# A change to a kernel

A Trainium2 kernel in raw Bass for eight cores. Each change is traced through the code before it is run; then its result is given, and at the end why.

## The inputs

From the reference program:

~~~python
kernel_name = 'mk_sandwich_d1_jaxref_1024_c45f63'
def setup_inputs(seed: int = 0):
    np.random.seed(seed)
    _w = jnp.asarray
    def _L0_attn_setup():
        import jax, jax.numpy as jnp
        import numpy as np
        DIM = 1024
        HEADS = 16
        DIM_HEAD = DIM // HEADS
        key = jax.random.key(seed)
        k_x, k_qkv, k_out_w, k_out_b = jax.random.split(key, 4)
        x = jax.random.normal(k_x, (2, 2048, DIM), dtype=jnp.float32)
        w_qkv = jax.random.normal(k_qkv, (3 * DIM, DIM), dtype=jnp.float32) * (1.0 / np.sqrt(DIM))
        w_out = jax.random.normal(k_out_w, (DIM, DIM), dtype=jnp.float32) * (1.0 / np.sqrt(DIM))
        b_out = jax.random.normal(k_out_b, (DIM,), dtype=jnp.float32) * 0.01
        return {'x': x, 'w_qkv': w_qkv, 'w_out': w_out, 'b_out': b_out}
    _L0_attn_in = _L0_attn_setup()
    def _L0_ffn_setup():
        import jax, jax.numpy as jnp
        import numpy as np
        D_IN, D_HID = (1024, 4096)
        def _ternary(key, shape):
            return jax.random.randint(key, shape, -1, 2).astype(jnp.float32)
        def _tlin(x, w, s):
            return jnp.einsum('bsi,oi->bso', x, w) * s
        key = jax.random.key(seed)
        ks = jax.random.split(key, 12)
        inv = lambda fan: 1.0 / np.sqrt(fan).astype(np.float32)
        return {'x': jax.random.normal(ks[0], (4, 2048, D_IN), dtype=jnp.float32), 'w1_w': _ternary(ks[1], (D_HID, D_IN)), 'w1_s': jax.random.uniform(ks[2], (D_HID,), dtype=jnp.float32) * inv(D_IN), 'w2_w': _ternary(ks[3], (D_HID, D_IN)), 'w2_s': jax.random.uniform(ks[4], (D_HID,), dtype=jnp.float32) * inv(D_IN), 'h1_w': _ternary(ks[5], (D_HID, D_HID)), 'h1_s': jax.random.uniform(ks[6], (D_HID,), dtype=jnp.float32) * inv(D_HID), 'h2_w': _ternary(ks[7], (D_HID, D_HID)), 'h2_s': jax.random.uniform(ks[8], (D_HID,), dtype=jnp.float32) * inv(D_HID), 'w3_w': _ternary(ks[9], (D_IN, D_HID)), 'w3_s': jax.random.uniform(ks[10], (D_IN,), dtype=jnp.float32) * inv(D_HID)}
    _L0_ffn_in = _L0_ffn_setup()
    _d = {
        "L0_attn_x": _L0_attn_in["x"],
        "L0_attn_w_qkv": _L0_attn_in["w_qkv"],
        "L0_attn_w_out": _L0_attn_in["w_out"],
        "L0_attn_b_out": _L0_attn_in["b_out"],
        "L0_ffn_w1_w": _L0_ffn_in["w1_w"],
        "L0_ffn_w1_s": _L0_ffn_in["w1_s"],
        "L0_ffn_w2_w": _L0_ffn_in["w2_w"],
        "L0_ffn_w2_s": _L0_ffn_in["w2_s"],
        "L0_ffn_h1_w": _L0_ffn_in["h1_w"],
        "L0_ffn_h1_s": _L0_ffn_in["h1_s"],
        "L0_ffn_h2_w": _L0_ffn_in["h2_w"],
        "L0_ffn_h2_s": _L0_ffn_in["h2_s"],
        "L0_ffn_w3_w": _L0_ffn_in["w3_w"],
        "L0_ffn_w3_s": _L0_ffn_in["w3_s"],
    }
    _x0 = _d["L0_attn_x"]
    _d["L0_attn_x"] = jax.random.normal(jax.random.fold_in(jax.random.key(seed), 1), (8, 4096, 1024), dtype=_x0.dtype)
    del _x0
    return _d
~~~

## The kernel

This version passes the check below. Parts that the changes do not touch are left out, as marked.

~~~python
import numpy as np
from contextlib import ExitStack
import concourse.bass as bass
import concourse.mybir as mybir
from concourse.bass_utils import run_bass_kernel_spmd
F32 = mybir.dt.float32
BF16 = mybir.dt.bfloat16
AF = mybir.ActivationFunctionType
ALU = mybir.AluOpType
D = 1024
FF = 4096
KD = D // 128
KF = FF // 128
NCORES = 8
EPS = 1e-5
# ... lines 16 to 23 stand in the diff
          [M_H1 + (1880 * i) // (127 - U_W) for i in range(128 - U_W)]
DN_AFTER = 8
E_AFTER = 12
PV_LAST = UNIT_AT[127] + 12
DN_LAST = PV_LAST + 16
OP_T = 61
# ... lines 30 to 35 stand in the diff
    nc = bass.Bass("TRN2", target_bir_lowering=False)
    x_f = nc.dram_tensor("x_f", [D, T], F32, kind="ExternalInput").ap()
    wqkv_s = nc.dram_tensor("wqkv_s", [3 * KD, 128, D], F32, kind="ExternalInput").ap()
    wall_s = nc.dram_tensor("wall_s", [NCH, 128, 4096], F32, kind="ExternalInput").ap()
    bout_s = nc.dram_tensor("bout_s", [128, KD], F32, kind="ExternalInput").ap()
    s1_v = nc.dram_tensor("s1_v", [128, KF], F32, kind="ExternalInput").ap()
    s2_v = nc.dram_tensor("s2_v", [128, KF], F32, kind="ExternalInput").ap()
    h1s_v = nc.dram_tensor("h1s_v", [128, KF], F32, kind="ExternalInput").ap()
    h2s_v = nc.dram_tensor("h2s_v", [128, KF], F32, kind="ExternalInput").ap()
    w3s_v = nc.dram_tensor("w3s_v", [128, KD], F32, kind="ExternalInput").ap()
    out_f = nc.dram_tensor("out_f", [D, T], F32, kind="ExternalOutput").ap()
    q_sc = nc.dram_tensor("q_sc", [KD, 128, T], BF16, kind="Internal").ap()
    ln_sc = nc.dram_tensor("ln_sc", [KD, 128, T], BF16, kind="Internal").ap()
    k_sc = nc.dram_tensor("k_sc", [KD, 128, T], BF16, kind="Internal").ap()
    v_sc = nc.dram_tensor("v_sc", [KD, 128, T], BF16, kind="Internal").ap()
    x1_sc = nc.dram_tensor("x1_sc", [KD, 128, T], F32, kind="Internal").ap()
    wall_b = nc.dram_tensor("wall_b", [NCH, 128, 4096], BF16, kind="Internal").ap()
# ... lines 53 to 61 left out
    with ExitStack() as octx:
        def sem(name):
            return octx.enter_context(nc.semaphore(name))
        def sbuf(ctx, name, cols, dt):
            return ctx.enter_context(nc.sbuf_tensor(name, [128, cols], dt))
        h0_sb = sbuf(octx, "h0_sb", KF * 512, BF16)
        hx_sb = sbuf(octx, "hx_sb", 2 * KD * 512, F32)
        wq_sb = h0_sb[:, 0:8192]
        lnb = [h0_sb[:, 8192 + 4096 * i:8192 + 4096 * (i + 1)] for i in range(2)]
        qt = [hx_sb.bitcast(BF16)[:, 4096 * i:4096 * (i + 1)] for i in range(2)]
        ones = sbuf(octx, "ones", 128, BF16)
        eps = sbuf(octx, "eps", 1, F32)
        bout_sb = sbuf(octx, "bout_sb", KD, F32)
        s1_sb = sbuf(octx, "s1_sb", KF, F32)
        s2_sb = sbuf(octx, "s2_sb", KF, F32)
        h1s_sb = sbuf(octx, "h1s_sb", KF, F32)
        h2s_sb = sbuf(octx, "h2s_sb", KF, F32)
        w3s_sb = sbuf(octx, "w3s_sb", KD, F32)
        psS = [octx.enter_context(nc.psum_tensor(f"psS{i}", [128, 1024], F32)) for i in range(2)]
        psP = octx.enter_context(nc.psum_tensor("psP", [128, 512], F32))
# ... lines 82 to 88 stand in the diff
            sq_sb = sbuf(ctx1, "sq_sb", KD * 512, BF16)
            kt = [sbuf(ctx1, f"kt{i}", KD * 512, BF16) for i in range(2)]
            vt = [sbuf(ctx1, f"vt{i}", KD * 512, BF16) for i in range(2)]
            m_sb = sbuf(ctx1, "m_sb", 512, F32)
            ms_sb = sbuf(ctx1, "ms_sb", 512, F32)
            va_sb = sbuf(ctx1, "va_sb", 512, F32)
            r_sb = sbuf(ctx1, "r_sb", 512, F32)
            tp = [sbuf(ctx1, f"tp{i}", 512, F32) for i in range(2)]
            wv = wkv_sb[:].rearrange("p (oj x) -> p oj x", x=1024)
            a_wq = [sem("a_wq0"), sem("a_wq1"), sem("a_wk"), sem("a_wv")]
            a_x0 = [sem(f"a_x0_{i}") for i in range(4)]
            a_x = [sem("a_x0"), sem("a_x1")]
            a_stq = sem("a_stq")
            a_stl = [sem("a_stl0"), sem("a_stl1")]
            a_stk = [sem("a_stk0"), sem("a_stk1")]
            a_stv = [sem("a_stv0"), sem("a_stv1")]
            a_sq = sem("a_sq")
# ... lines 106 to 110 left out
            a_v = sem("a_v")
# ... lines 112 to 116 left out
            with nc.Block() as block:
                @block.sync
                def _(e):
# ... lines 120 to 130 left out
                    for j in range(NB):
                        if j + 2 < NB:
# ... lines 133 to 139 left out
                        elif j in Q_BLOCKS[2:]:
# ... lines 141 to 146 left out
                                    in_=kt[j % 2][:].rearrange("p (c t) -> p c t", t=512)
                                    ).then_inc(a_stk[j % 2], 16)
                        e.wait_ge(a_ve, 8 * j + 8)
                        e.dma_start(out=v_3d[:, :, col(j)],
                                    in_=vt[j % 2][:].rearrange("p (c t) -> p c t", t=512)
                                    ).then_inc(a_stv[j % 2], 16)
                    e.wait_ge(d_cst, 96)
                    e.wait_ge(a_stq, 16)
                    e.wait_ge(a_stl[0], 32)
                    e.wait_ge(a_stl[1], 48)
                    for s in (*a_stk, *a_stv):
                        e.wait_ge(s, 16 * (NB // 2))
                @block.gpsimd
                def _(e):
                    e.wait_ge(a_x0[2], 16)
                    for oj in range(24):
                        w = wq_sb if oj < 8 else wkv_sb
# ... lines 164 to 169 stand in the diff
                        x_landed(e, j)
                        e.wait_ge(a_st, 2 * j)
                        e.activation(out=sq_sb[:], in_=xt[j % 2][:], func=AF.Square).then_inc(a_sq, 1)
                    def rstd(j):
                        e.wait_ge(a_ln, lnv(j, 4))
                        e.activation(out=va_sb[:], in_=va_sb[:], func=AF.Ln,
                                     bias=eps[:]).then_inc(a_rs, 1)
                        e.wait_ge(a_rs, 2 * j + 1)
                        e.activation(out=r_sb[:], in_=va_sb[:], func=AF.Exp,
                                     scale=-0.5).then_inc(a_rs, 1)
                    e.wait_ge(v_one, 2)
                    for i in range(4):
                        e.wait_ge(a_x0[i], 16)
                        e.activation(out=sq_sb[:, 1024 * i:1024 * (i + 1)],
                                     in_=xt[0][:, 1024 * i:1024 * (i + 1)],
                                     func=AF.Square).then_inc(a_sq, 1)
                    rstd(0)
                    for j in range(NB):
                        if j + 1 < NB:
                            square(j + 1)
                        for oc in range(0 if j == 0 else 8, 16):
# ... lines 191 to 194 left out
                            e.copy(out=(qt if oc < 8 else kt)[j % 2][:, col(oc % 8)],
                                   in_=psF[n % 3][:]).then_inc(a_qc, 1)
                            if oc == 14 and j + 1 < NB:
                                rstd(j + 1)
                        v4 = vt[j % 2][:].rearrange("p (c t d) -> p c t d", t=4, d=128)
                        for i in range(8):
                            t4, g = i // 2, i % 2
                            e.wait_ge(a_v, 8 * j + i + 1)
# ... lines 203 to 207 left out
                def _(e):
                    e.memset(ones[:], 1.0).then_inc(v_one, 1)
                    e.memset(eps[:], EPS).then_inc(v_one, 1)
                    def ln1(j):
# ... lines 212 to 217 left out
                        else:
                            x_landed(e, j)
                            if j >= 2:
                                e.wait_ge(a_v, 8 * (j - 1))
# ... lines 222 to 247 left out
                    for j in range(NB):
                        ln1(j)
                @block.tensor
                def _(e):
# ... lines 252 to 276 left out
                    for j in range(NB):
                        lb = lnb[j % 2]
                        for oc in range(0 if j == 0 else 8, 16):
# ... lines 280 to 282 left out
                            if j == 0 and oc in (0, 2, 8):
                                e.wait_ge(a_wq[(0, 2, 8).index(oc)], (32, 96, 128)[(0, 2, 8).index(oc)])
                            if n >= 3:
                                e.wait_ge(a_qc, n - 2)
                            for k in range(KD):
                                if oc == (0 if j == 0 else 8):
                                    e.wait_ge(a_ln, lnv(j, 6 + 2 * k))
                                m = e.matmul(psF[n % 3][:], w[:, k * 128:(k + 1) * 128],
                                             lb[:, col(k)], start=(k == 0), stop=(k == KD - 1))
                            m.then_inc(a_qk, 1)
                            if oc == 11 and j + 1 < NB:
# ... lines 294 to 296 left out
                        for i in range(8):
# ... lines 298 to 305 left out
                            m.then_inc(a_v, 1)
        with ExitStack() as ctx2:
# ... lines 308 to 324 left out
            mT, vT, rT = (sbuf(ctx2, n, 512, F32) for n in ("mT", "vT", "rT"))
            tT = [sbuf(ctx2, f"tT{i}", 512, F32) for i in range(2)]
            xr_sb = [sbuf(ctx2, f"xr{i}", 512, F32) for i in range(2)]
            cs_sb = [sbuf(ctx2, f"cs{i}", 512, BF16) for i in range(2)]
            qs_sb = [sbuf(ctx2, f"qs{i}", 512, BF16) for i in range(2)]
            e_sb = [e_all[:, i * 1024:(i + 1) * 1024] for i in range(4)]
            acc_sb = [acc_all[:, i * 1024:(i + 1) * 1024] for i in range(2)]
            af_sb = e_all
            sq_sb = acc_all.bitcast(BF16)
            h1o_sb = hx_sb.bitcast(BF16)
            ffn_sb = hx_sb[:, 0:KD * 512]
            x1_sb = hx_sb[:, KD * 512:2 * KD * 512]
            d_w = [sem(f"d_w{i}") for i in range(NS)]
            d_ws = [sem(f"d_ws{i}") for i in range(NS)]
            d_kv = [sem("d_kv0"), sem("d_kv1")]
            d_xr = [sem("d_xr0"), sem("d_xr1")]
            d_x1c = [sem("d_x1c0"), sem("d_x1c1")]
# ... lines 342 to 348 stand in the diff
            p_s = sem("p_s")
            p_pv = sem("p_pv")
            p_dn = sem("p_dn")
            p_op = sem("p_op")
            p_st3 = sem("p_st3")
            p_st2 = sem("p_st2")
            p_stf = sem("p_stf")
            p_f = sem("p_f")
            c_e = sem("c_e")
            c_r = sem("c_r")
            c_af = sem("c_af")
            c_x = sem("c_x")
            c_rs3 = sem("c_rs3")
            c_rs2 = sem("c_rs2")
            c_rsf = sem("c_rsf")
            c_th = sem("c_th")
            c_g = sem("c_g")
            c_cq = sem("c_cq")
            v_sc2 = sem("v_sc2")
            v_acc = sem("v_acc")
            v_pv = sem("v_pv")
            v_o = sem("v_o")
            v_sq = sem("v_sq")
            v_l3 = sem("v_l3")
            v_l2 = sem("v_l2")
            v_lf = sem("v_lf")
            v_w = sem("v_w")
            v_ff = sem("v_ff")
            def chunks(r):
                out = [] if r == 0 else list(range(C_H1 + OP_T))
                out += [C_WO, C_WO + 1] if r < NB else []
                return out + ([] if r == 0 else list(range(C_H1 + OP_T, C_WO)))
            def first(r):
                return 0 if r == 0 else 2 + NCH * (r - 1)
            def place(r, c):
                return first(r) + chunks(r).index(c)
# ... lines 385 to 391 stand in the diff
                @block.gpsimd
                def _(e):
                    def slot_free(r, c):
                        f = 136 * (r - 1)
                        if c >= C_WO:
                            e.wait_ge(p_op, 8 * r + 4 * (c - C_WO + 1))
                        elif c >= C_W3:
                            e.wait_ge(p_f, f + 128 + c - C_W3 + 1)
                        elif c >= C_H1:
                            e.wait_ge(p_f, f + 64 + c - C_H1 + 1)
                        else:
                            e.wait_ge(p_f, f + 4 * (c + 1))
                    order = [(r, c) for r in range(NB + 1) for c in chunks(r)]
                    stores = [0] * NS
                    def kept(i):
                        return order[i][0] == kept_in(order[i][1])
                    def lq_load(i):
                        e.wait_ge(p_q, 8 * (i - 1))
# ... lines 410 to 425 stand in the diff
                            q_store(5)
                            q_store(6)
                        if i >= NS:
# ... lines 429 to 434 stand in the diff
                            landed(e, i - 1)
                            e.dma_start(out=wall_b[order[i - 1][1]], in_=stg[(i - 1) % NS][:]
                                        ).then_inc(d_ws[(i - 1) % NS], 16)
                            stores[(i - 1) % NS] += 1
                @block.sync
                def _(e):
                    def kv_load(g):
                        pc, a = g % 8, g // 8
                        if g >= 2:
# ... lines 444 to 450 stand in the diff
                        e.wait_ge(d_x1s, 16 * (f + 1))
                        for c in range(KD):
                            if 8 * f + c >= 2:
                                fp, cp = divmod(8 * f + c - 2, 8)
                                e.wait_ge(v_lf, 27 * fp + 3 + 3 * (cp + 1))
                            e.dma_start(out=xr_sb[c % 2][:], in_=x1_sc[c][:, col(f)]
                                        ).then_inc(d_x1c[c % 2], 16)
                        e.wait_ge(v_lf, 27 * (f + 1))
                        e.dma_start(out=out_3d[:, :, col(f)],
                                    in_=ffn_sb.rearrange("p (c t) -> p c t", t=512)).then_inc(d_out, 16)
                    kv_load(0)
                    kv_load(1)
                    for r in range(NB + 1):
                        if r >= 2:
                            last_ln(r - 2)
                        if r == NB:
                            break
                        for pc in range(8):
                            if 8 * r + pc + 2 < 8 * NB:
# ... lines 470 to 479 left out
                    last_ln(NB - 1)
                    e.wait_ge(d_out, 16 * NB)
                @block.scalar
                def _(e):
                    def exps(a, u):
                        for i in range(2):
# ... lines 486 to 488 left out
                            if s >= 4:
# ... lines 490 to 494 left out
                                elif tp < 30:
# ... lines 496 to 500 left out
                    def reciprocal(g):
# ... lines 502 to 504 left out
                        e.activation(out=lnr_sb[:], in_=psF[g % 2][:] if g < 8 else psP[:],
# ... lines 506 to 510 left out
                    def rstd(v, out, n, ready, at, done):
                        e.wait_ge(ready, at)
                        e.activation(out=v[:], in_=v[:], func=AF.Ln, bias=eps[:]).then_inc(done, 1)
                        e.wait_ge(done, 2 * n + 1)
                        e.activation(out=out[:], in_=v[:], func=AF.Exp, scale=-0.5).then_inc(done, 1)
                    def tanh(f, oj):
                        n = 32 * f + oj
                        e.wait_ge(p_f, 136 * f + 2 * oj + 1)
                        if n >= 2:
                            e.wait_ge(v_w, 2 * (n - 2) + 1 + (0 if oj >= 2 else 0))
                        e.activation(out=th_sb[oj % 2][:], in_=psF[(2 * oj) % 3][:], func=AF.Tanh,
                                     scale=s1h_sb[:, oj:oj + 1]).then_inc(c_th, 1)
                    def gelu(f, t):
                        out, scale = (h1o_sb, h1s_sb) if t < KF else (h0_sb, h2s_sb)
                        oj = t % KF
                        e.wait_ge(p_f, 136 * f + 64 + t + 1)
                        if t == 0:
# ... lines 528 to 534 stand in the diff
                                     scale=scale[:, oj:oj + 1]).then_inc(c_g, 1)
                    def copy_square(f, oj):
                        e.wait_ge(v_ff, 8 * f + oj + 1)
                        if 8 * f + oj >= 2:
                            e.wait_ge(p_stf, 8 * f + oj - 1)
                        e.copy(out=cs_sb[oj % 2][:], in_=ffn_sb[:, col(oj)]).then_inc(c_cq, 1)
                        e.activation(out=qs_sb[oj % 2][:], in_=ffn_sb[:, col(oj)],
                                     func=AF.Square).then_inc(c_cq, 1)
# ... lines 543 to 549 stand in the diff
                            e.wait_ge(p_op, 8 * a + oc + 1)
                            e.activation(out=af_sb[:, col(oc)], in_=bank[oc % 2], func=AF.Identity,
                                         bias=bout_sb[:, oc:oc + 1]).then_inc(c_af, 1)
                    def x1_square(a, c):
                        e.wait_ge(v_l3, 27 * a + 3 + 3 * (c + 1))
                        if c == 0:
                            e.wait_ge(p_st3, 2 * (a + 1))
                        e.copy(out=ln2_sb[:, col(c)], in_=x1_sb[:, col(c)]).then_inc(c_x, 1)
                        e.activation(out=sq_sb[:, col(c)], in_=x1_sb[:, col(c)],
                                     func=AF.Square).then_inc(c_x, 1)
                    def last_rstd(f):
                        rstd(vT, rT, f, v_lf, 27 * f + 3, c_rsf)
                    e.wait_ge(v_sc2, 2)
                    for r in range(NB + 1):
                        f = r - 1
                        if r == 0:
                            for u in range(128):
                                exps(0, u)
# ... lines 568 to 589 stand in the diff
                        def attend(m):
                            nonlocal u_next
                            if r >= NB:
                                return
                            while u_next < 128 and UNIT_AT[u_next] < m:
                                if u_next % 16 == 1 and u_next > 1:
                                    reciprocal(8 * r + u_next // 16 - 1)
                                exps(r, u_next)
                                u_next += 1
                        if r >= 2:
                            copy_square(f - 1, 7)
                        for oj in range(KF):
                            attend(16 * oj + 8)
                            tanh(f, oj)
                            if oj == 1 and r >= 2:
                                last_rstd(f - 1)
                        for t in range(0, 2 * KF, 2):
# ... lines 607 to 609 left out
                            if t == OP_T - 3 and r < NB:
                                reciprocal(8 * r + 7)
                                outproj(r)
                            if t == OP_T - 1 and r < NB:
                                rstd(vT, rT, r, v_l3, 27 * r + 3, c_rs3)
                        for oj in range(KD - 1):
                            if r < NB:
                                for c in range(3 * oj, min(3 * oj + 3, KD)):
                                    x1_square(r, c)
                            if oj == 3 and r < NB:
                                rstd(vT, rT, r, v_l2, 19 * r + 3, c_rs2)
                            copy_square(f, oj)
                    copy_square(NB - 1, 7)
                    last_rstd(NB - 1)
                @block.vector
                def _(e):
                    def sums(g, tk):
# ... lines 627 to 634 left out
                        elif 2 <= tk < 30:
# ... lines 636 to 647 left out
                    def even_sums(g, tk):
# ... lines 649 to 651 left out
                        if tk == 2:
                            if g >= 2:
                                e.wait_ge(v_acc, acc_at(g - 1))
                            e.tensor_tensor(out=acc, in0=e_sb[(s - 2) % 4], in1=e_sb[s % 4],
                                            op=ALU.add).then_inc(v_acc, 1)
                        elif tk > 2:
                            e.wait_ge(v_acc, acc_at(g) + tk // 2 - 1)
                            e.tensor_tensor(out=acc, in0=acc, in1=e_sb[s % 4],
                                            op=ALU.add).then_inc(v_acc, 1)
                        if tk == 30:
                            e.wait_ge(v_acc, acc_at(g) + 15)
                            if g >= 1:
                                e.wait_ge(p_dn, g)
                            e.tensor_copy(out=hi_sb[:], in_=acc).then_inc(v_acc, 1)
                            e.wait_ge(v_acc, acc_at(g) + 16)
                            e.tensor_tensor(out=lo_sb[:], in0=acc, in1=hi_sb[:],
                                            op=ALU.subtract).then_inc(v_acc, 1)
# ... lines 669 to 675 stand in the diff
                        for i in range(2):
                            sums(8 * a + u // 16, 2 * (u % 16) + i)
                    def product_out(g):
                        e.wait_ge(p_pv, 32 * (g + 1))
                        if g >= 1:
                            e.wait_ge(v_o, g)
                        e.tensor_copy(out=pvc_sb[:], in_=psP[:]).then_inc(v_pv, 1)
                    def normalize(g):
                        e.wait_ge(c_r, 2 * g + 2)
                        e.wait_ge(v_pv, g + 1)
                        if g >= 8 and g % 8 == 0:
                            e.wait_ge(p_op, 8 * (g // 8))
                        e.tensor_tensor(out=o_sb[:, col(g % 8)], in0=pvc_sb[:], in1=rec_sb[:],
                                        op=ALU.mult).then_inc(v_o, 1)
                    def moments(m, v, tmp, sum_ps, sq_ps, done, base, st, st_at):
                        e.wait_ge(st, st_at)
                        e.tensor_scalar(out=m[:], in0=sum_ps, scalar1=1.0 / D,
# ... lines 693 to 733 left out
                    def last_moments(f):
                        e.wait_ge(v_l2, 19 * min(f + 2, NB))
                        if f >= 1:
                            e.wait_ge(v_lf, 27 * f)
                        moments(mT, vT, tT[0], psF[2][:], psP[:], v_lf, 27 * f, p_stf, 8 * (f + 1))
# ... lines 739 to 758 left out
                    def result_out(f, oj):
                        e.wait_ge(p_f, 136 * f + 128 + oj + 1)
                        e.tensor_scalar(out=ffn_sb[:, col(oj)], in0=psF[oj % 2][:],
                                        scalar1=w3s_sb[:, oj:oj + 1], scalar2=None,
                                        op0=ALU.mult).then_inc(v_ff, 1)
                    e.wait_ge(d_cst, 96)
                    e.tensor_scalar(out=s1h_sb[:], in0=s1_sb[:], scalar1=0.5, scalar2=None,
                                    op0=ALU.mult).then_inc(v_sc2, 1)
                    e.wait_ge(v_sc2, 1)
                    e.tensor_tensor(out=s12_sb[:], in0=s1h_sb[:], in1=s2_sb[:],
                                    op=ALU.mult).then_inc(v_sc2, 1)
                    for r in range(NB + 1):
                        f = r - 1
                        if r == 0:
                            for n in range(8):
                                q_out(n)
                            for u in range(128):
                                if u % 16 == 0 and u:
                                    product_out(u // 16 - 1)
# ... lines 778 to 785 stand in the diff
                            ln3_moments(0)
                            for c in range(KD):
                                ln3(0, c)
                            ln2_moments(0)
                            for c in range(KD):
                                ln2(0, c)
                            continue
                        u_next = 0
                        def attend(m):
                            nonlocal u_next
                            if r >= NB:
                                return
                            while u_next < 128 and UNIT_AT[u_next] + E_AFTER <= m:
                                g = 8 * r + u_next // 16 - 1
                                if u_next % 16 == 0 and u_next:
                                    product_out(g)
                                if u_next % 16 == 1 and u_next > 1:
# ... lines 803 to 807 left out
                        for oj in range(KF):
# ... lines 809 to 811 left out
                            e.scalar_tensor_tensor(out=u_sb[oj % 2][:], in0=th_sb[oj % 2][:], scalar=1.0,
                                                   in1=psF[(2 * oj) % 3][:], op0=ALU.add,
# ... lines 814 to 819 left out
                            e.scalar_tensor_tensor(out=h0_sb[:, col(oj)], in0=psF[(2 * oj + 1) % 3][:],
# ... lines 821 to 825 left out
                        if r < NB:
# ... lines 827 to 830 left out
                        for oj in range(KD):
                            if r < NB:
# ... lines 833 to 840 left out
                    last_moments(NB - 1)
                    for c in range(KD):
                        last_ln(NB - 1, c)
                @block.tensor
                def _(e):
# ... lines 846 to 860 left out
                    def products(a, u):
                        for i in range(2):
# ... lines 863 to 878 left out
                            if a == 0 and tk % 2:
                                for hh in range(2):
                                    m = e.matmul(psF[g % 2][hh * 64:(hh + 1) * 64, :], ones[:, 0:64],
                                                 e_sb[s % 4][:, col(hh)], start=(tk == 1), stop=False,
                                                 skip_group_check=True)
                            m.then_inc(p_pv, 1)
                    def row_sums(g):
                        if g >= 8:
                            e.wait_ge(v_pv, g + 1)
                        e.wait_ge(v_acc, acc_at(g + 1))
                        src = (hi_sb[:], lo_sb[:]) if g < 8 else (hi_sb[:], lo_sb[:], e_sb[2], e_sb[3])
                        for i in range(len(src)):
                            for hh in range(2):
                                m = e.matmul((psF[g % 2] if g < 8 else psP)[hh * 64:(hh + 1) * 64, :],
                                             ones[:, 0:64], src[i][:, col(hh)], start=(g >= 8 and i == 0),
                                             stop=(i == len(src) - 1), skip_group_check=True)
                        m.then_inc(p_dn, 1)
                    def q_tile(n, ks=range(KD)):
                        i, oc = divmod(n, 8)
                        if ks[0] == 0:
                            if i >= 2 and oc == 0:
# ... lines 900 to 913 stand in the diff
                                         skip_group_check=True)
                        if ks[-1] == KD - 1:
                            m.then_inc(p_q, 1)
                    def outproj(a):
                        e.wait_ge(v_o, 8 * (a + 1))
                        for oc in range(KD):
                            i = place(a, C_WO + oc // 4)
                            if oc % 4 == 0:
                                landed(e, i)
                            if oc >= 2:
                                e.wait_ge(c_af, 8 * a + oc - 1)
                            w = stg[i % NS][:, (oc % 4) * 1024:(oc % 4 + 1) * 1024]
                            for k in range(KD):
                                m = e.matmul(bank[oc % 2], w[:, k * 128:(k + 1) * 128],
                                             o_sb[:, col(k)], start=(k == 0), stop=(k == KD - 1))
                            m.then_inc(p_op, 1)
# ... lines 930 to 951 left out
                    def last_stats(f, oj):
                        e.wait_ge(c_cq, 16 * f + 2 * (oj + 1))
                        if oj == 0 and f + 1 < NB:
                            e.wait_ge(c_r, 2 * (8 * (f + 1) + 7) + 1)
                        e.matmul(psF[2][:], ones[:], cs_sb[oj % 2][:], start=(oj == 0),
                                 stop=(oj == KD - 1), skip_group_check=True)
                        e.matmul(psP[:], ones[:], qs_sb[oj % 2][:], start=(oj == 0),
                                 stop=(oj == KD - 1), skip_group_check=True).then_inc(p_stf, 1)
                    for r in range(NB + 1):
                        f = r - 1
                        if r == 0:
                            for n in range(8):
                                q_tile(n)
                            for u in range(128):
                                scores(0, u)
                                if u:
# ... lines 968 to 986 stand in the diff
                        sums_next = 0
                        def attend(m):
                            nonlocal u_next, sums_next
                            if r >= NB:
                                return
                            if u_next < 128 and UNIT_AT[u_next] <= m:
                                scores(r, u_next)
                                if u_next:
                                    products(r, u_next - 1)
                                u_next += 1
                            if sums_next < 7 and u_next > 16 * (sums_next + 1) and \
                                    UNIT_AT[16 * (sums_next + 1)] + DN_AFTER <= m:
                                row_sums(8 * r + sums_next)
                                sums_next += 1
                            if m == PV_LAST:
                                products(r, 127)
                            if m == DN_LAST:
                                row_sums(8 * r + 7)
                            if m == OP_AT:
                                outproj(r)
                            if m == ST3_AT:
                                ln3_stats(r)
                        for oj in range(KF):
                            i = place(r, oj // 2)
                            if oj % 2 == 0:
                                landed(e, i)
                            for h in range(2):
                                n = 2 * oj + h
                                w = stg[i % NS][:, (oj % 2) * 2048 + h * 1024:(oj % 2) * 2048 + (h + 1) * 1024]
                                if n >= 3:
                                    e.wait_ge(v_w, 64 * f + n - 2)
# ... lines 1018 to 1028 stand in the diff
                                        e.wait_ge(v_l2, 19 * f + 3 + 2 * (k + 1))
                                    m = e.matmul(psF[n % 3][:], w[:, k * 128:(k + 1) * 128],
                                                 ln2_sb[:, col(k)], start=(k == 0), stop=(k == KD - 1),
                                                 skip_group_check=True)
                                m.then_inc(p_f, 1)
                                if n == 0 and f >= 1:
                                    last_stats(f - 1, 7)
                        for t in range(2 * KF):
                            n = 64 + t
                            i = place(r, C_H1 + t)
                            src = h0_sb if t < KF else h1o_sb
                            attend(M_H1 + 32 * t)
                            landed(e, i)
                            if t < 3:
                                e.wait_ge(v_w, 64 * f + n - 2)
                            else:
                                e.wait_ge(c_g, 64 * f + t - 2)
                            for k in range(KF):
# ... lines 1047 to 1052 left out
                                m = e.matmul(psF[n % 3][:], stg[i % NS][:, k * 128:(k + 1) * 128],
# ... lines 1054 to 1056 left out
                        for oj in range(KD):
# ... lines 1058 to 1063 left out
                            for k in range(KF):
                                if oj == 0:
                                    e.wait_ge(c_g, 64 * f + 32 + k + 1)
                                if oj == 3 and k == 8 and r < NB:
                                    ln2_stats(r)
                                m = e.matmul(psF[oj % 2][:], stg[i % NS][:, k * 128:(k + 1) * 128],
# ... lines 1070 to 1074 left out
                    last_stats(NB - 1, 7)
    return nc
def _stage_weight(w):
    O, I = w.shape
# ... lines 1079 to 1090 left out
def kernel(L0_attn_x, L0_attn_w_qkv, L0_attn_w_out, L0_attn_b_out,
# ... lines 1092 to 1097 left out
    shared = {
        "wqkv_s": _stage_weight(np.asarray(L0_attn_w_qkv, f32)),
        "wall_s": _stage_all(np.asarray(L0_ffn_w1_w, f32), np.asarray(L0_ffn_w2_w, f32),
# ... lines 1101 to 1118 left out
~~~

## The check

Each version is built for the chip and then run in the instruction-level simulator with its race detector on. The run must end, and the outputs must be finite and agree with the reference within bounds. A version can fail by a data race, a semaphore race, a deadlock, NaN or inf, wrong values, a read of memory that it has not written, or a refusal by the build. The simulator fills memory that was never written with NaN and refuses most reads of bytes that still belong to an earlier tile.

## Change 1, to the kernel above

~~~diff
--- before.py
+++ after.py
@@ -16,8 +16,9 @@
 C_W, C_H1, C_H2, C_W3, C_WO = 0, 16, 48, 80, 88
 NCH = 90
 NS = 4
+EARLY = 64
 def kept_in(c):
-    return (0 if c >= 88 else 1) + c % 4
+    return -1 if EARLY <= c < 88 else (0 if c >= 88 else 1) + c % 4
 M_H1, M_H2, M_W3 = 512, 1536, 2560
 U_W = 20
 UNIT_AT = [128 + 19 * u for u in range(U_W)] + \
@@ -30,6 +31,7 @@
 OP_AT = M_H1 + 32 * OP_T
 ST3_AT = OP_AT + 12
 Q_BLOCKS = [6, 7, 1, 2, 3, 4, 5]
+Q_PART = {u: 3 * (u // 4) + u % 4 - 1 for u in range(128) if u % 4}
 def build_program(T):
     NB = T // 512
     TKT = T // 128
@@ -82,7 +84,10 @@
         psF = [octx.enter_context(nc.psum_tensor(f"psF{i}", [128, 512], F32)) for i in range(3)]
         bank = [psS[0][:, 0:512], psS[0][:, 512:1024], psS[1][:, 0:512], psS[1][:, 512:1024]]
         d_cst = sem("d_cst")
+        d_cv = [sem("d_cv0"), sem("d_cv1")]
         v_one = sem("v_one")
+        def convert(e, c):
+            e.dma_start(out=wall_b[c], in_=wall_s[c]).then_inc(d_cv[0 if c < EARLY + 7 else 1], 16)
         with ExitStack() as ctx1:
             wkv_sb = sbuf(ctx1, "wkv_sb", 16 * 1024, BF16)
             xt = [sbuf(ctx1, f"xt{i}", KD * 512, F32) for i in range(2)]
@@ -164,6 +169,9 @@
                         e.dma_start(out=w[:, (oj if oj < 8 else oj - 8) * 1024:
                                           ((oj if oj < 8 else oj - 8) + 1) * 1024],
                                     in_=wqkv_s[oj]).then_inc(a_wq[(oj + 8) // 8 if oj >= 2 else 0], 16)
+                    for j in range(1, NB):
+                        e.wait_ge(a_v, 8 * j)
+                        convert(e, EARLY + j - 1)
                 @block.scalar
                 def _(e):
                     def square(j):
@@ -342,7 +350,7 @@
             d_x1s = sem("d_x1s")
             d_out = sem("d_out")
             d_lq = [sem("d_lq0"), sem("d_lq1")]
-            d_qst = sem("d_qst")
+            d_qst = [sem(f"d_qst{i}") for i in range(len(Q_BLOCKS))]
             p_q = sem("p_q")
             v_q = sem("v_q")
             c_q = sem("c_q")
@@ -385,7 +393,7 @@
             def landed(e, i):
                 e.wait_ge(d_w[i % NS], 16 * (i // NS + 1))
             def q_bank(n):
-                return psF[1 + n % 2] if n < 8 else psF[2] if n < 40 else psF[2 * (n % 2)]
+                return psF[1 + n % 2] if n < 8 else psF[2] if n < 32 else psF[2 * (n % 2)]
             def acc_at(g):
                 return 17 * g if g < 8 else 136 + 31 * (g - 8)
             with nc.Block() as block:
@@ -410,16 +418,18 @@
                         e.dma_start(out=lnb[i % 2].rearrange("p (c t) -> p c t", t=512),
                                     in_=ln_3d[:, :, col(Q_BLOCKS[i])]).then_inc(d_lq[i % 2], 16)
                     def q_store(i):
-                        if i < 5:
+                        if i < 4:
                             e.wait_ge(v_q, 8 * (i + 1))
                         else:
-                            e.wait_ge(c_q, 8 * (i - 4))
+                            e.wait_ge(c_q, 8 * (i - 3))
                         e.dma_start(out=q_3d[:, :, col(Q_BLOCKS[i])],
                                     in_=qt[i % 2].rearrange("p (c t) -> p c t", t=512)
-                                    ).then_inc(d_qst, 16)
+                                    ).then_inc(d_qst[i], 16)
                     for i, (r, c) in enumerate(order):
                         if i == NS:
                             for b in range(5):
+                                for early in range(EARLY + 7 + (17 * b) // 5, EARLY + 7 + (17 * (b + 1)) // 5):
+                                    convert(e, early)
                                 q_store(b)
                                 lq_load(b + 2)
                         if i == NS + 2:
@@ -429,6 +439,9 @@
                             slot_free(*order[i - NS])
                             if kept(i - NS):
                                 e.wait_ge(d_ws[i % NS], 16 * stores[i % NS])
+                        if (r, c) == (1, EARLY):
+                            e.wait_ge(d_cv[0], 16 * 7)
+                            e.wait_ge(d_cv[1], 16 * (88 - EARLY - 7))
                         e.dma_start(out=stg[i % NS][:], in_=wall_s[c] if r <= kept_in(c) else wall_b[c]
                                     ).then_inc(d_w[i % NS], 16)
                         if i >= 1 and kept(i - 1):
@@ -444,7 +457,7 @@
                             e.wait_ge(p_pv, 32 * (g - 1))
                         e.dma_start(out=k_sb[g % 2][:], in_=k_sc[pc]).then_inc(d_kv[g % 2], 16)
                         if pc == 0 and a >= 1:
-                            e.wait_ge(d_qst, 16 * (Q_BLOCKS.index(a) + 1))
+                            e.wait_ge(d_qst[Q_BLOCKS.index(a)], 16)
                         e.dma_start(out=q_sb[g % 2][:], in_=q_sc[pc][:, col(a)]).then_inc(d_kv[g % 2], 16)
                         e.dma_start(out=v_sb[g % 2][:], in_=v_sc[pc]).then_inc(d_kv[g % 2], 16)
                     def last_ln(f):
@@ -528,7 +541,8 @@
                             if f >= 1:
                                 e.wait_ge(d_out, 16 * f)
                             else:
-                                e.wait_ge(d_qst, 16 * len(Q_BLOCKS))
+                                e.wait_ge(d_qst[5], 16)
+                                e.wait_ge(d_qst[6], 16)
                             e.wait_ge(d_x1s, 16 * min(f + 1, NB))
                             e.wait_ge(v_l2, 19 * min(f + 1, NB))
                         e.activation(out=out[:, col(oj)], in_=psF[(64 + t) % 3][:], func=AF.Gelu,
@@ -543,7 +557,7 @@
                     def q_out(n):
                         e.wait_ge(p_q, n + 1)
                         if n % 8 == 0:
-                            e.wait_ge(d_qst, 16 * (n // 8 - 1))
+                            e.wait_ge(d_qst[n // 8 - 2], 16)
                         e.copy(out=qt[n // 8 % 2][:, col(n % 8)], in_=q_bank(n)[:]).then_inc(c_q, 1)
                     def outproj(a):
                         for oc in range(KD):
@@ -568,22 +582,18 @@
                                 if u % 16 == 2 and u > 2:
                                     reciprocal(u // 16 - 1)
                             reciprocal(7)
-                            for n in range(40, 44):
+                            for n in range(32, 37):
                                 q_out(n)
                             outproj(0)
-                            for n in range(44, 48):
+                            for n in range(37, 41):
                                 q_out(n)
                             rstd(vT, rT, 0, v_l3, 3, c_rs3)
-                            for c in range(4):
+                            q_out(41)
+                            for c in range(KD):
                                 x1_square(0, c)
-                            q_out(48)
-                            q_out(49)
-                            for c in range(4, KD):
-                                x1_square(0, c)
-                            q_out(50)
-                            q_out(51)
+                                q_out(42 + c)
                             rstd(vT, rT, 0, v_l2, 3, c_rs2)
-                            for n in range(52, 56):
+                            for n in range(50, 56):
                                 q_out(n)
                             continue
                         u_next = 0
@@ -669,7 +679,7 @@
                     def q_out(n):
                         e.wait_ge(p_q, n + 1)
                         if n % 8 == 0 and n >= 16:
-                            e.wait_ge(d_qst, 16 * (n // 8 - 1))
+                            e.wait_ge(d_qst[n // 8 - 2], 16)
                         e.tensor_copy(out=qt[n // 8 % 2][:, col(n % 8)],
                                       in_=q_bank(n)[:]).then_inc(v_q, 1)
                     def unit(a, u):
@@ -778,8 +788,8 @@
                                 even_sums(u // 16, 2 * (u % 16))
                                 if u % 16 == 3 and u > 3:
                                     normalize(u // 16 - 1)
-                                if u % 4 == 3:
-                                    q_out(8 + u // 4)
+                                if u in Q_PART and Q_PART[u] % 4 == 3:
+                                    q_out(8 + Q_PART[u] // 4)
                             product_out(7)
                             normalize(7)
                             squares(0)
@@ -900,14 +910,14 @@
                                 e.wait_ge(d_lq[i % 2], 16 * (i // 2))
                             if 2 <= n < 8:
                                 e.wait_ge(v_q, n - 1)
-                            elif 8 <= n < 40:
+                            elif 8 <= n < 32:
                                 e.wait_ge(v_q, n)
-                            elif n == 40:
+                            elif n == 32:
                                 e.wait_ge(c_r, 13)
-                            elif n == 41:
-                                e.wait_ge(v_q, 40)
-                            elif n >= 42:
-                                e.wait_ge(c_q, n - 41)
+                            elif n == 33:
+                                e.wait_ge(v_q, 32)
+                            elif n >= 34:
+                                e.wait_ge(c_q, n - 33)
                         for k in ks:
                             m = e.matmul(q_bank(n)[:], wq_sb[:, oc * 1024 + k * 128:oc * 1024 + (k + 1) * 128],
                                          lnb[i % 2][:, col(k)], start=(k == 0), stop=(k == KD - 1),
@@ -968,19 +978,21 @@
                                     products(0, u - 1)
                                 if u % 16 == 1 and u > 1:
                                     row_sums(u // 16 - 1)
-                                q_tile(8 + u // 4, range(2 * (u % 4), 2 * (u % 4) + 2))
+                                if u in Q_PART:
+                                    p = Q_PART[u]
+                                    q_tile(8 + p // 4, range(2 * (p % 4), 2 * (p % 4) + 2))
                             products(0, 127)
                             row_sums(7)
-                            for n in range(40, 44):
+                            for n in range(32, 37):
                                 q_tile(n)
                             outproj(0)
-                            for n in range(44, 48):
+                            for n in range(37, 41):
                                 q_tile(n)
                             ln3_stats(0)
-                            for n in range(48, 52):
+                            for n in range(41, 50):
                                 q_tile(n)
                             ln2_stats(0)
-                            for n in range(52, 56):
+                            for n in range(50, 56):
                                 q_tile(n)
                             continue
                         u_next = 0
@@ -1018,11 +1030,11 @@
                                 elif n < 2 and f >= 1:
                                     e.wait_ge(v_ff, 8 * (f - 1) + 6 + n + 1)
                                 elif n == 0:
-                                    e.wait_ge(c_q, 15)
+                                    e.wait_ge(c_q, 23)
                                 elif f >= 1:
                                     e.wait_ge(v_lf, 27 * (f - 1) + 1)
                                 elif n == 2:
-                                    e.wait_ge(c_q, 16)
+                                    e.wait_ge(c_q, 24)
                                 for k in range(KD):
                                     attend(8 * n + k)
                                     if n == 0:
~~~

### Trace

**Step 1. Hunks in order.**
- `EARLY = 64`; `kept_in` gives -1 for chunks 64 to 87.
- `Q_PART` maps units with `u % 4` nonzero to part numbers.
- `d_cv` (two semaphores) and `convert`: a DRAM-to-DRAM casting DMA from `wall_s[c]` to `wall_b[c]`.
- First-phase gpsimd: waits on `a_v`, then converts.
- `d_qst` becomes seven semaphores.
- `q_bank`: the split moves from 40 to 32.
- Second-phase gpsimd: `q_store` split at 4, 17 converts, a wait before load (1, 64).
- `kv_load`, `gelu` and both `q_out` use indexed `d_qst`.
- Scalar, vector and tensor: q tiles regrouped; tile waits move from 40 to 32; the first FF waits become `c_q` 23 and 24.

**Step 2. Are all 24 chunks converted, once each?** Here T = 4096, so NB = 8. The first phase runs j = 1 to 7 and gives `EARLY + j - 1` = 64 to 70. In the second phase `(17 * b) // 5` gives bounds 0, 3, 6, 10, 13, 17, hence chunks 71 to 87. `d_cv[0 if c < EARLY + 7 else 1]` sends 7 increments of 16 to the first semaphore and 17 to the second. The waits are `16 * 7` and `16 * (88 - EARLY - 7)` = 16 * 17. Each wait asks for everything its semaphore ever receives, so no subset of DMAs can meet it.

**Step 3. Is the convert legal?** It changes F32 to BF16 and is issued by gpsimd. The Trainium skill's DMA page ties casts to the software descriptor path on GpSimd, so the engine is right. Shapes are [128, 4096] on both sides, and DRAM to DRAM involves no partition rule.

**Step 4. Can a load read `wall_b[64..87]` early?** With `kept_in` = -1, `r <= kept_in(c)` is false, so every such load takes `wall_b`. `chunks(1)` lists 0 to 76, then 88 and 89, then 77 to 87, so (1, 64) comes first. The two `d_cv` waits stand before that load on the issuing queue, and all later loads follow it. The converts complete before any reader is issued. The old slot stores for these chunks vanish, because `kept(i)` compares r with -1; nothing else writes those rows. Chunks 88 and 89 still give 0 and 1. `stores` counts only kept slots, and its wait is guarded by the same `kept(i - NS)`.

**Step 5. Could the first-phase waits stall?** `e.wait_ge(a_v, 8 * j)` reaches 56; tensor raises `a_v` to 64 through `m.then_inc(a_v, 1)`. They follow the weight loads on gpsimd, so those loads are not delayed.

**Step 6. Parts of the q tiles.** `Q_PART`: u = 1, 2, 3, 5 give 0, 1, 2, 3; u = 65 gives 48; u = 127 gives 95. That is 96 parts, four per tile, tiles 8 to 31. Tile 8 takes k ranges 0-1, 2-3, 4-5, 6-7. The vector side calls `q_out(8 + Q_PART[u] // 4)` at part 3 of each: u = 5 gives tile 8, u = 10 tile 9, u = 15 tile 10, u = 127 tile 31. Every tile is evacuated once, and `v_q` ends at 8 + 24 = 32.

**Step 7. Can the unit loop lock?** Tile 11 starts at u = 17 and needs `v_q` 11, from vector unit 15. That unit needs scores and exponents up to 15, all issued earlier. Tile 15 ends at p = 31, u = 42; the next tile starts at u = 43, after tensor has issued `row_sums(1)` at u = 33, so vector can have passed `normalize(1)` at u = 35. A `product_out` at u = 16(g+1) needs products that tensor issues in that iteration ahead of its `q_tile`. No wait points forward.

**Step 8. PSUM banks.** Tiles 8 to 31 use `psF[2]`; tile 8 follows tile 7 there, closed by `v_q >= n`, which now also precedes the sums of g = 1 into `psF[1]` at u = 17 and later. Products at u = 1 write sums only to `psF[0]`, which tiles 0 to 7 never use.
Tile 32 uses `psF[0]`, last read by the reciprocal of g = 6. `c_r >= 13` is 2*6+1, the first increment of that reciprocal, the Ln that reads the bank. `row_sums(7)` is in `psF[1]`. Tile 33 uses `psF[2]`, freed by `v_q >= 32`. Tile 34 waits `c_q >= 1`, tile 55 `c_q >= 22` (tile 53 copied). Each closes on its own bank.
The FF pass: n = 0 takes `psF[0]`, last used by tile 54, the 23rd scalar copy; n = 2 takes `psF[2]`, tile 55, the 24th. Both constants match.

**Step 9. Order of scalar against tensor in the tail.** Tensor: 32-36, outproj, 37-40, ln3 stats, 41-49, ln2 stats, 50-55. Scalar: 32-36, outproj, 37-40, rstd, 41, then x1_square(c) with 42+c for c = 0 to 7 (42 to 49), rstd, 50-55. Tile 40 needs copy 38, before the rstd. Tile 43 needs copy 41, after an rstd that depends on stats already issued. Tile 49 needs copy 47; ln2 stats follow 49, and scalar's eight x1_squares need only tiles up to 48 before the last of them. Tile 52 needs copy 50, after the second rstd, whose stats precede it. No cycle.
The bodies of `ln3_stats` and `ln2_stats` are left out. In later rounds they run while `psF[0..2]` carry FF work, but the bank they use is not printed.

**Step 10. gpsimd queue against the tail.** Tile 16 needs `lq_load(2)`, after `q_store(0)` (`v_q` 8) and `p_q` 8. Tile 32 needs `lq_load(4)`, after `v_q` 24 and `p_q` 24. Tile 40 needs `lq_load(5)`, after `v_q` 32. Tile 48 needs `lq_load(6)`, after `q_store(4)`: `c_q >= 8`, i.e. copy 39, and `p_q` 40. All precede. The outproj chunks are loads 0 and 1, issued before `i == NS`. Stores 5 and 6 ask for `c_q` 16 and 24, and 24 is the scalar total. Load 6 comes behind them but feeds only round 1.

**Step 11. The `qt` buffers.** Copy 16 waits `d_qst[0]`, 24 `d_qst[1]`, 32 `d_qst[2]`, 40 `d_qst[3]`, 48 `d_qst[4]`: each is the previous store from the same half. The handover from vector to scalar at 32 is covered, since store 2 itself waited for `v_q` 24. `gelu` overwrites `hx_sb` after `d_qst[5]` and `d_qst[6]`, the last store of each half; earlier ones are implied by the scalar's own waits. `kv_load` waits `d_qst[Q_BLOCKS.index(a)]` at pc 0, for a = 1 to 7, indices 2, 3, 4, 5, 6, 0, 1. The Trainium skill warns that in-flight DMAs sharing a semaphore mix their partial counts; one semaphore per store removes that.

**Step 12. Weighing.** No fault is found. The riskiest new access is the read of converted weights from `wall_b`, closed by `e.wait_ge(d_cv[1], 16 * (88 - EARLY - 7))` with its partner. The bank takeover at tile 32 is closed by `e.wait_ge(c_r, 13)`. What remains open is hidden code in the statistics helpers and any builder limit on semaphores. The forecast is a pass.

Verdict before the run: it passes the check (chance of passing: 88 in 100).

### Result

The version passed the check. It also gave the right result on a Trainium2 chip.

## Why change 1 passed

A near version failed with a data race:

~~~text
RaceCondition: Single-core race (core 0)
READ(wall_b) without proper synchronization with prior op WRITE(wall_b) that updates d_cv1 to 272, but this READ only waited on d_cv1 >= 160. Both are SDMA packets (numbered per (queue, engine) ring, over the whole run, in the order their producers registered them): prior is packets on SWDGE queue 0 (qPoolDynamic) engines 0,1,2,3,4,5,6,7,8,9,10,11,12,13,14,15 (#61 on engine 0); current is packets on SWDGE queue 0 (qPoolDynamic) engines 0,1,2,3,4,5,6,7,8,9,10,11,12,13,14,15 (#64 on engine 0): the two DMAs spray these bytes over their engines differently (or the simulator does not know which eng [cut]
[cut]
~~~

From that version to this one:

~~~diff
--- before.py
+++ after.py
@@ -429,6 +429,6 @@
                         if i == NS:
                             for b in range(5):
-                                for c in range(EARLY + 7 + (17 * b) // 5, EARLY + 7 + (17 * (b + 1)) // 5):
-                                    convert(e, c)
+                                for early in range(EARLY + 7 + (17 * b) // 5, EARLY + 7 + (17 * (b + 1)) // 5):
+                                    convert(e, early)
                                 q_store(b)
                                 lq_load(b + 2)
~~~

The place where the near version broke was the convert loop nested in `for i, (r, c) in enumerate(order):`. Its body runs at `i == NS`, before the load below has chosen its source with `wall_s[c] if r <= kept_in(c) else wall_b[c]`. This version names the inner variable `early`, so `c` survives.

The near version wrote `for c in range(...)`, a Python rule of the code: the inner loop rebinds the outer name. At i = 4 the pair is (1, 2). After the five trips `c` is 87, and `kept_in(87)` is -1, so the load took `wall_b[87]` instead of `wall_s[2]`. The test `(r, c) == (1, EARLY)` was false, so no `d_cv` wait preceded it.

That matches the message. The prior write raises d_cv1 to 272 = 16 * 17, the convert of chunk 87, and the read follows shortly on the same Pool queue (#61, then #64). No printed line waits for 160, so the detector likely derived that figure. The DMA skill page says two DMAs on one queue are not ordered; only the completion semaphore orders them. Even when ordered, the slot would have held the wrong chunk (not run).

With `c` intact, the first `wall_b` read of a converted chunk is (1, 64), behind both full `d_cv` waits: 112 and 272.

The trace in hindsight. The forecast was right. Step 4 decided it: the `d_cv` waits stand before (1, 64) and ask for every increment. That argument assumes `c` still holds the order's chunk at the load; no step checked which names the nested loop binds, the point on which the near version failed. Step 2 counted the converts correctly but did not look at the name `early`.

One detail of step 7 is false: an iteration u = 16(g+1) has u % 4 equal to 0, so it is not in `Q_PART` and runs no `q_tile`. The products are still issued there, so the step's conclusion stands. 

Step 9 rested on the left-out bodies of `ln3_stats` and `ln2_stats`, and step 12 left those and a builder limit on semaphores open. The pass settles both for this build and simulator run, and the separate chip run gave the right result.

To carry over. When a loop is inserted inside a loop that builds the instruction stream, check that its variable does not rebind a name that later lines of the outer body still read, here `c` choosing between `wall_s[c]` and `wall_b[c]`.
